# A change to a kernel

A Trainium2 kernel in raw Bass for eight cores. Each change is traced through the code before it is run; then its result is given, and at the end why.

## The inputs

From the reference program:

~~~python
kernel_name = 'mk_prb_d1_jaxref_1024_72dfa4'
~~~

The reference program's inputs, by name, type and shape, before any split over the cores:

~~~text
L0_attn_x: float32 [4, 4096, 1024]
L0_attn_qkv_w: float32 [1024, 3072]
L0_attn_qkv_b: float32 [3072]
L0_attn_rq_w: float32 [1024, 256]
L0_attn_rq_b: float32 [256]
L0_attn_rkv_w: float32 [1024, 512]
L0_attn_rkv_b: float32 [512]
L0_attn_rout_w: float32 [256, 1024]
L0_attn_rout_b: float32 [1024]
L0_attn_out_w: float32 [1024, 1024]
L0_attn_out_b: float32 [1024]
L0_attn_gl_w: float32 [64, 1]
L0_attn_gr_w: float32 [64, 1]
L0_ffn_w_gate: float32 [4096, 1024]
L0_ffn_w_up: float32 [4096, 1024]
L0_ffn_w_down: float32 [1024, 4096]
~~~

## The kernel

This version passes the check below. Parts that the changes do not touch are left out, as marked.

~~~python
import numpy as np
import ml_dtypes
from contextlib import ExitStack
import concourse.bass as bass
import concourse.mybir as mybir
from concourse.bass_utils import run_bass_kernel_spmd
from concourse.alu_op_type import AluOpType as Alu
F32 = mybir.dt.float32
BF16 = mybir.dt.bfloat16
F16 = mybir.dt.float16
I16 = mybir.dt.int16
FP8 = mybir.dt.float8e4
AFT = mybir.ActivationFunctionType
AX = mybir.AxisListType
D = 1024
S = 4096
B = 4
NH = 16
HD = 64
WIN = 128
LD = 256
LH = 4
NLAT = 64
INNER = 4096
T = 2048
NT = 16
NEG = -1.0e9
C_H = 12609024.0
H_OFF = 1536.0
EPS = 1e-5
ARENA0 = 23552
ARENA_CAP = 229376
NXB = 9
def build_nc():
    nc = bass.Bass("TRN2", target_bir_lowering=False)
    def din(name, shape, dt=F32):
        return nc.dram_tensor(name, list(shape), dt, kind="ExternalInput").ap()
# ... lines 38 to 53 left out
    outb_in = din("outb_in", [128, D])
    glgr_in = din("glgr_in", [128, 2, HD])
    identb_in = din("identb_in", [128, 128], BF16)
    identh_in = din("identh_in", [128, 128], F16)
# ... lines 58 to 61 left out
    y = nc.dram_tensor("y", [T, D], F32, kind="ExternalOutput").ap()
    xq_scr = nc.dram_tensor("xq_scr", [NT, 128, D], BF16, kind="Internal").ap()
    attn_scr = nc.dram_tensor("attn_scr", [NT, 128, D], F32, kind="Internal").ap()
    def nbytes(shape, dt):
        size = 1 if dt == FP8 else 2 if dt in (BF16, F16) else 4
        return int(np.prod(shape[1:])) * size
    def AT(name, shape, dt, off):
        assert off % 32 == 0, (name, off)
        assert off + nbytes(shape, dt) <= ARENA_CAP - ARENA0, name
        t = nc.alloc_sbuf_tensor_at(name, list(shape), dt, offset=ARENA0 + off)
        return t.ap()
    cursor = [0]
    def NEXT(name, shape, dt):
        off = cursor[0]
        cursor[0] = (off + nbytes(shape, dt) + 31) // 32 * 32
        return AT(name, shape, dt, off)
    identb = NEXT("identb", [128, 128], BF16)
    identh = NEXT("identh", [128, 128], F16)
    sxr = NEXT("sxr", [128, NT], F32)
    gsc = NEXT("gsc", [128, NT], F32)
    usc = NEXT("usc", [128, NT], F32)
    wsc = NEXT("wsc", [128, 8], F32)
    absS = NEXT("absS", [128, 96], F32)
    stt = NEXT("stt", [128, 4], F32)
    wrow = NEXT("wrow", [128, 4], F32)
    onesf = NEXT("onesf", [128, 130], F32)
    am = NEXT("am", [128, 1], F32)
    t1 = NEXT("t1", [128, 1], F32)
    t3 = NEXT("t3", [128, 1], F32)
    hmax = NEXT("hmax", [128, 128], F32)
    sh_t = NEXT("sh_t", [128, 4], F32)
    dsc_t = NEXT("dsc_t", [128, 4], F32)
    F0 = cursor[0]
    lmask_t = NEXT("lmask_t", [128, 3, 128], BF16)
    latmask_t = NEXT("latmask_t", [128, 16, 64], BF16)
    bins = NEXT("bins", [128, 2], F32)
    qkb = NEXT("qkb", [128, 16], F32)
    rqb = NEXT("rqb", [128, 2], F32)
    rkvb = NEXT("rkvb", [128, 4], F32)
    vb = NEXT("vb", [128, D], F32)
    routb = NEXT("routb", [128, D], F32)
    glgr = NEXT("glgr", [128, 2, HD], F32)
    bvg = NEXT("bvg", [128, NH], F32)
    rbg = NEXT("rbg", [128, NH], F32)
    XN = NEXT("XN", [128, 17, 8, 128], BF16)
    Wqkv = NEXT("Wqkv", [128, 8, 3 * D], BF16)
    Wrq = NEXT("Wrq", [128, 8, LD], BF16)
    Wvg = NEXT("Wvg", [128, 8, NH], BF16)
    Wout = NEXT("Wout", [128, 8, D], BF16)
    RVO = NEXT("RVO", [128, 2, D], BF16)
    RVOg = NEXT("RVOg", [128, 2, NH], BF16)
    ROLL0 = cursor[0]
    q_fm = NEXT("q_fm", [128, 2, 8, 128], BF16)
    rq_fm = NEXT("rq_fm", [128, 2, 128], BF16)
    rkz = NEXT("rkz", [128, 2, 2, 64], BF16)
    k_fm = NEXT("k_fm", [128, 3, 8, 128], BF16)
    vext = NEXT("vext", [128, 3, NH, 66], BF16)
    P = NEXT("P", [128, 2, 4, 256], BF16)
    PT = NEXT("PT", [128, 2, 8, 128], BF16)
    lsf = NEXT("lsf", [128, 4, 64], F32)
    lpb = NEXT("lpb", [128, 256], BF16)
    lpT = NEXT("lpT", [128, 2, 128], BF16)
    slabA = NEXT("slabA", [128, 4, 1024], F32)
    ROLL1 = cursor[0]
    AVs = NEXT("AVs", [128, NH, 66], F32)
    rem = NEXT("rem", [128, D], F32)
    m1 = NEXT("m1", [128, D], BF16)
    m2 = NEXT("m2", [128, D], BF16)
    mixT = NEXT("mixT", [128, 8, 128], BF16)
    OB0 = cursor[0]
    obuf = NEXT("obuf", [128, 2, D], F32)
    XR0 = cursor[0]
    xres = NEXT("xres", [128, 2, D], F32)
    smax = NEXT("smax", [128, 2, 4], F32)
    lm = NEXT("lm", [128, 4], F32)
    lr = NEXT("lr", [128, 4], F32)
    rs = NEXT("rs", [128, NH], F32)
    zt = NEXT("zt", [128, NH], F32)
    et = NEXT("et", [128, NH], F32)
    ga = NEXT("ga", [128, NH], F32)
    gb = NEXT("gb", [128, NH], F32)
    rgl = NEXT("rgl", [128, NH], F32)
    bst = NEXT("bst", [128, 5, 2, 6], F32)
    mvv = NEXT("mvv", [128, 2, 5, 2], F32)
    ve = NEXT("ve", [128, 2, 5], F32)
    sd = NEXT("sd", [128, 2, 5], F32)
    r0 = NEXT("r0", [128, 5], F32)
    tt = NEXT("tt", [128, 5], F32)
    rr = NEXT("rr", [128, 2, 5], F32)
    nm = NEXT("nm", [128, 2, 5], F32)
    amx = NEXT("amx", [128, 5], F32)
    amn = NEXT("amn", [128, 5], F32)
    sq = NEXT("sq", [128, 2, 5], F32)
    xb = AT("xb", [128, NXB, D], F32, ROLL0)
    xnb = AT("xnb", [128, 3, D], BF16, ROLL0 + 4096 * NXB)
    assert ROLL0 + 4096 * NXB + 6144 <= ROLL1
    xqt = AT("xqt", [128, 4, D], BF16, XR0)
    wtmp = AT("wtmp", [128, NH, HD], F32, ROLL1)
    rkvw = AT("rkvw", [128, 8, 2 * LD], BF16, OB0)
    CX0 = OB0 - 3 * 2048 - 4096
    Wrout = AT("Wrout", [128, 2, D], BF16, CX0)
    pooled = AT("pooled", [128, D], BF16, CX0 + 4096)
    pooledT = AT("pooledT", [128, 8, 64], BF16, CX0 + 6144)
    rvz = AT("rvz", [128, 2, 2, 64], BF16, CX0 + 8192)
    poolz = AT("poolz", [128, 196], BF16, CX0 + 8192 + 512)
    WG = AT("WG", [128, 8, INNER], FP8, F0)
    WU = AT("WU", [128, 8, INNER], FP8, F0 + 32768)
    WD = AT("WD", [128, 32, D], FP8, F0 + 65536)
    H = AT("H", [128, 3, INNER], F32, F0 + 98304)
    XQ = AT("XQ", [128, 4, 8, 128], BF16, F0 + 147456)
    slab = AT("slab", [128, 4, 2048], F32, F0 + 155648)
    xh = AT("xh", [128, 2, 32, 128], BF16, F0 + 155648)
    atl = AT("atl", [128, 2, D], F32, F0 + 172032)
    yb = AT("yb", [128, 2, D], F32, F0 + 180224)
    sg_sb = AT("sg_sb", [128, 2, 512], F32, F0 + 188416)
    outb = AT("outb", [128, D], F32, F0 + 192512)
    psum = nc.alloc_psum_tensor("psum", [128, 4096], F32).ap()
    pb = [psum[:, 512 * i:512 * i + 512] for i in range(8)]
    pd = psum[:, 2048:3072]
    es = ExitStack()
    def sem(name):
        return es.enter_context(nc.semaphore(name))
    def sem2(name):
        return [sem(name + "0"), sem(name + "1")]
    pe_done = sem("pe_done")
    act_done = sem("act_done")
    dve_done = sem("dve_done")
    pool_done = sem("pool_done")
    def stage_start(e, n):
        e.wait_ge(pe_done, n)
        e.wait_ge(act_done, n)
        e.wait_ge(dve_done, n)
        e.wait_ge(pool_done, n)
    def stage_end(e, own):
        e.drain().then_inc(own, 1)
    x_in = [sem("x_in%d" % i) for i in range(NXB)]
    const_in = sem("const_in")
    ident_in = sem("ident_in")
    ln_step = sem("ln_step")
    ve_ready = sem("ve_ready")
    mean_ready = sem("mean_ready")
    sd_ready = sem("sd_ready")
    rr_ready = sem("rr_ready")
    z_ready = sem("z_ready")
    sq_ready = sem("sq_ready")
    xn_ready = sem("xn_ready")
    xr_ready = sem("xr_ready")
    xn_used = sem("xn_used")
    xt_mm = sem("xt_mm")
    xqt_mm = sem("xqt_mm")
    x_evac = sem("x_evac")
    xq_evac = sem("xq_evac")
    xq_out = [sem("xq_out%d" % i) for i in range(4)]
    ones_ready = sem("ones_ready")
    wv_in = sem("wv_in")
    wq_in = sem("wq_in")
    gd_step = sem("gd_step")
    GROUPS = [list(range(0, 5))] + [list(range(a, a + 4))
                                    for a in range(5, 33, 4)]
    NG = len(GROUPS)
    def x_src(j):
        if j == 0:
            return x_halo[:, :]
        if j <= NT:
            return x_own[128 * (j - 1):128 * j, :]
        return x_other[128 * (j - 17):128 * (j - 16), :]
    def is_own(j):
        return 1 <= j <= NT
    def sp_ln(e):
        e.dma_start(out=identb[:, :], in_=identb_in[:, :]).then_inc(ident_in, 16)
        e.dma_start(out=identh[:, :], in_=identh_in[:, :]).then_inc(ident_in, 16)
        e.dma_start(out=poolz[:, :], in_=poolz_in[:, :]).then_inc(ident_in, 16)
        for j in range(33):
# ... lines 235 to 246 left out
            if j == 8:
                for dst, src in [
                    (lmask_t[:, :, :], lmask[:, :, :]),
                    (latmask_t[:, :, :], latmask[:, :, :]),
# ... lines 251 to 254 left out
                ]:
                    e.dma_start(out=dst, in_=src).then_inc(const_in, 16)
    def dve_ln(e):
        n = 0
# ... lines 259 to 261 left out
        for g, js in enumerate(GROUPS):
# ... lines 263 to 278 left out
            e.tensor_scalar(out=ve[:, b, 0:m], in0=mvv[:, b, 0:m, 1],
                            scalar1=EPS, scalar2=None,
                            op0=Alu.add).then_inc(ve_ready, 1)
            for k in own:
                e.tensor_scalar(out=xb[:, js[k] % NXB, :],
# ... lines 284 to 298 left out
            e.tensor_scalar(out=tt[:, 0:m], in0=tt[:, 0:m], scalar1=-0.5,
                            scalar2=1.5, op0=Alu.mult,
                            op1=Alu.add).then_inc(ln_step, 1)
            n += 1
            e.wait_ge(ln_step, n)
# ... lines 304 to 312 left out
            if own:
                lo, hi = own[0], own[-1] + 1
                t0 = js[lo] - 1
                for k in range(lo, hi):
                    e.wait_ge(z_ready, js[k])
                    inst = e.reduce_max(amx[:, k:k + 1],
                                        xb[:, js[k] % NXB, :], axis=AX.X,
                                        apply_absolute_value=True)
                inst.then_inc(ln_step, 1)
                n += 1
# ... lines 323 to 345 left out
        def x_copy(j):
            e.wait_ge(xt_mm, j + 1)
            e.copy(XN[:, j, :, :].rearrange("p a n -> p (a n)"),
                   pb[j % 4].bitcast(BF16)).then_inc(x_evac, 1)
        def xq_copy(i):
            e.wait_ge(xqt_mm, i + 1)
            if i >= 4:
                e.wait_ge(xq_out[i % 4], 16 * (i // 4))
            e.activation(out=xqt[:, i % 4, :], in_=pb[6 + i % 2].bitcast(F16),
                         func=AFT.Copy, bias=-H_OFF).then_inc(xq_evac, 1)
# ... lines 356 to 391 left out
    def pe_ln(e):
        e.wait_ge(ident_in, 48)
        for g, js in enumerate(GROUPS):
            for j in js:
                e.wait_ge(xn_ready, j + 1)
                if j <= NT:
# ... lines 398 to 400 left out
                    for c in range(8):
                        sl = slice(128 * c, 128 * c + 128)
                        inst = e.transpose(bank[:, sl], xnb[:, j % 3, sl],
                                           identb[:, :])
                    inst.then_inc(xt_mm, 1)
                if j == 0:
# ... lines 407 to 428 left out
    def pool_ln(e):
# ... lines 430 to 445 left out
        for r in range(10):
            if r < 8:
                row, dst = Wqkv[:, r, 2048:3072], Wvg[:, r, :]
            else:
                row, dst = (vb, routb)[r - 8][:, :], (bvg, rbg)[r - 8][:, :]
            if n:
                e.wait_ge(gd_step, n)
            e.tensor_tensor(
                out=wtmp[:, :, :],
                in0=row.rearrange("p (h d) -> p h d", h=NH),
                in1=glgr[:, 1 if r == 9 else 0, :].unsqueeze(1).broadcast_to(
                    [128, NH, HD]), op=Alu.mult).then_inc(gd_step, 1)
            n += 1
            for w in (32, 16, 8, 4, 2, 1):
                e.wait_ge(gd_step, n)
                out = wtmp[:, :, 0:w] if w > 1 else dst.unsqueeze(2)
                e.tensor_tensor(out=out, in0=wtmp[:, :, 0:w],
                                in1=wtmp[:, :, w:2 * w],
                                op=Alu.add).then_inc(gd_step, 1)
                n += 1
        e.wait_ge(wq_in, 16 * 6)
# ... lines 467 to 508 left out
    e_gate = sem("e_gate")
    m1_done = sem("m1_done")
    m2_done = sem("m2_done")
    mt_mm = sem("mt_mm")
    mt_evac = sem("mt_evac")
    o_mm = sem("o_mm")
    o_evac = sem("o_evac")
    o_out = sem2("o_out")
    def s_view(p):
        return psum[:, 1024 * p:1024 * p + 1024].rearrange(
            "p (b h j) -> p h b j", b=2, h=4)
# ... lines 520 to 535 left out
    def pe_attn(e):
        def qk_chunk(bank, col, half, j):
            for oc in range(4):
                c0 = col + 512 * half + 128 * oc
                for kk in range(8):
                    inst = e.matmul(bank[:, 128 * oc:128 * oc + 128],
                                    Wqkv[:, kk, c0:c0 + 128], XN[:, j, kk, :],
                                    start=(kk == 0), stop=(kk == 7))
            return inst
        def v_chunk(bank, half, j):
            c0 = 2048 + 512 * half
            for kk in range(8):
                inst = e.matmul(bank[:, :], XN[:, j, kk, :],
                                Wqkv[:, kk, c0:c0 + 512],
                                start=(kk == 0), stop=(kk == 7))
            return inst
        def vgate_chunk(bank, j):
            for kk in range(8):
                inst = e.matmul(bank[:, 256:272], XN[:, j, kk, :],
                                Wvg[:, kk, :], start=(kk == 0),
                                stop=(kk == 7))
            return inst
        def rq_chunk(bank, j):
            for oc in range(2):
                for kk in range(8):
                    inst = e.matmul(bank[:, 128 * oc:128 * oc + 128],
                                    Wrq[:, kk, 128 * oc:128 * oc + 128],
                                    XN[:, j, kk, :], start=(kk == 0),
                                    stop=(kk == 7))
            return inst
        def scores(t, hh):
            for p in range(2):
                e.matmul(pb[2 * p][:, :], identb[:, :],
                         lmask_t[:, 0, :].unsqueeze(1).broadcast_to(
                             [128, 4, 128]), start=True, stop=False)
                e.matmul(pb[2 * p + 1][:, :], identb[:, :],
                         lmask_t[:, 2 if t == 0 else 1, :].unsqueeze(
                             1).broadcast_to([128, 4, 128]),
                         start=True, stop=False)
            for i in range(4):
                oc = 4 * hh + i
                sl = slice(128 * i, 128 * i + 128)
                for kc in range(2):
                    for p in range(2):
                        rows = slice(64 * p, 64 * p + 64)
                        inst = e.matmul(pb[2 * p + kc][:, sl],
                                        q_fm[rows, t % 2, oc, :],
                                        k_fm[rows, (t + 1 - kc) % 3, oc, :],
                                        start=False, stop=(i == 3))
            inst.then_inc(s_mm, 1)
        def p_turn(t, g):
            bank = pb[4].bitcast(BF16)
            for i in range(4):
                for kc in range(2):
                    o = 128 * (2 * i + kc)
                    inst = e.transpose(bank[:, o:o + 128],
                                       P[:, g % 2, i, 128 * kc:128 * kc + 128],
                                       identb[:, :])
            inst.then_inc(t_mm, 1)
        def values(t, g):
            for i in range(4):
                h = 8 * (g // 2) + 2 * i + g % 2
                for kc in range(2):
                    inst = e.matmul(pb[5][:, 66 * i:66 * i + 66],
                                    PT[:, g % 2, 2 * i + kc, :],
                                    vext[:, (t + 1 - kc) % 3, h, :],
                                    start=(kc == 0), stop=(kc == 1))
            inst.then_inc(a_mm, 1)
        def remote(half):
            for pair in range(2):
                inst = e.matmul(pb[6 + half][:, :], lpT[:, pair, :],
                                RVO[:, pair, 512 * half:512 * half + 512],
                                start=(pair == 0), stop=(pair == 1))
            inst.then_inc(r_mm, 1)
# ... lines 610 to 614 left out
        for c in range(8):
            inst = e.transpose(bank[:, 64 * c:64 * c + 64],
                               pooled[0:64, 128 * c:128 * c + 128],
                               identb[0:64, 0:64])
        inst.then_inc(pl_tr, 1)
        e.wait_ge(k_evac, 1)
# ... lines 621 to 638 left out
        for pair in range(2):
            for half in range(2):
                inst = e.matmul(pb[2 * pair + half][:, :], rvz[:, pair, :, :],
                                Wrout[:, pair, 512 * half:512 * half + 512],
                                start=True, stop=True)
        inst.then_inc(rvo_mm, 1)
        e.wait_ge(k_evac, 3)
        qk_chunk(pb[7], 0, 0, 1).then_inc(q_mm, 1)
        e.wait_ge(k_evac, 4)
        qk_chunk(pb[6], 0, 1, 1).then_inc(q_mm, 1)
        e.wait_ge(q_evac, 1)
        v_chunk(pb[7], 0, 1).then_inc(v_mm, 1)
        e.wait_ge(q_evac, 2)
        v_chunk(pb[6], 1, 1).then_inc(v_mm, 1)
        e.wait_ge(v_evac, 3)
        rq_chunk(pb[7], 1)
        vgate_chunk(pb[7], 1).then_inc(rq_mm, 1)
        for t in range(NT + 1):
            now = t < NT
            nxt = t + 1 < NT
            prev = t >= 1
            if now:
                e.wait_ge(q_evac, 2 * t + 2)
                e.wait_ge(k_evac, 2 * t + 4)
                if prev:
                    e.wait_ge(ex_done, 4 * t)
                else:
                    e.wait_ge(rvo_ready, 1)
                scores(t, 0)
                e.wait_ge(rq_evac, t + 2)
                e.wait_ge(v_evac, 2 * t + 4)
                e.wait_ge(r_evac, 2 * t)
                e.matmul(pb[6][:, 0:256], identb[:, :],
                         latmask_t[:, t, :].unsqueeze(1).broadcast_to(
                             [128, 4, 64]), start=True, stop=False)
                for oc in range(2):
                    inst = e.matmul(pb[6][:, 128 * oc:128 * oc + 128],
                                    rq_fm[:, oc, :], rkz[:, oc, :, :],
                                    start=False, stop=(oc == 1))
                inst.then_inc(ls_mm, 1)
            if nxt:
                qk_chunk(pb[7], 1024, 0, t + 2).then_inc(k_mm, 1)
                e.wait_ge(lsub, t + 1)
                qk_chunk(pb[6], 1024, 1, t + 2).then_inc(k_mm, 1)
            if now:
                e.wait_ge(ex_done, 4 * t + 1)
                e.wait_ge(pt_evac, 4 * t)
                p_turn(t, 0)
            if nxt:
                e.wait_ge(k_evac, 2 * t + 5)
                qk_chunk(pb[7], 0, 0, t + 2).then_inc(q_mm, 1)
            if now:
                e.wait_ge(ex_done, 4 * t + 2)
                e.wait_ge(pt_evac, 4 * t + 1)
                p_turn(t, 1)
                e.wait_ge(a_evac, 4 * t)
                values(t, 0)
                scores(t, 1)
            if prev:
                e.wait_ge(m1_done, t)
                e.wait_ge(m2_done, t)
                for half in range(2):
                    if half == 0 and nxt:
                        e.wait_ge(k_evac, 2 * t + 6)
                    elif half == 0 and now:
                        e.wait_ge(lsub, t + 1)
                    elif half == 0:
                        e.wait_ge(r_evac, 2 * t)
                    elif nxt:
                        e.wait_ge(q_evac, 2 * t + 3)
                    else:
                        e.wait_ge(rq_evac, t + 2)
                    for c in range(4):
                        f = slice(512 * half + 128 * c,
                                  512 * half + 128 * c + 128)
                        dst = pb[6 + half][:, 128 * c:128 * c + 128]
                        e.matmul(dst, m1[:, f], identb[:, :],
                                 start=True, stop=False)
                        inst = e.matmul(dst, m2[:, f], identb[:, :],
                                        start=False, stop=True)
                    inst.then_inc(mt_mm, 1)
            if now:
                e.wait_ge(pt_evac, 4 * t + 2)
                e.wait_ge(a_evac, 4 * t + 1)
                values(t, 1)
                e.wait_ge(lnorm, t + 1)
                bank = pb[4].bitcast(BF16)
                e.transpose(bank[:, 0:128], lpb[:, 0:128], identb[:, :])
                e.transpose(bank[:, 128:256], lpb[:, 128:256],
                            identb[:, :]).then_inc(lt_mm, 1)
            if nxt:
                if prev:
                    e.wait_ge(mt_evac, 2 * t - 1)
                else:
                    e.wait_ge(k_evac, 2 * t + 6)
                qk_chunk(pb[6], 0, 1, t + 2).then_inc(q_mm, 1)
            if prev:
                e.wait_ge(mt_evac, 2 * t)
                for half in range(2):
                    if half == 1 and nxt:
                        e.wait_ge(q_evac, 2 * t + 4)
                    for kk in range(8):
                        inst = e.matmul(pb[7 - half][:, :], mixT[:, kk, :],
                                        Wout[:, kk,
                                             512 * half:512 * half + 512],
                                        start=(kk == 0), stop=(kk == 7))
                    inst.then_inc(o_mm, 1)
            if now:
                e.wait_ge(ex_done, 4 * t + 3)
                e.wait_ge(lt_evac, t + 1)
                p_turn(t, 2)
            if nxt:
                if prev:
                    e.wait_ge(o_evac, 2 * t - 1)
                else:
                    e.wait_ge(q_evac, 2 * t + 3)
                v_chunk(pb[7], 0, t + 2).then_inc(v_mm, 1)
            if now:
                if prev:
                    e.wait_ge(o_evac, 2 * t)
                else:
                    e.wait_ge(q_evac, 2 * t + 4)
                remote(0)
                e.wait_ge(ex_done, 4 * t + 4)
                e.wait_ge(pt_evac, 4 * t + 3)
                p_turn(t, 3)
                e.wait_ge(a_evac, 4 * t + 2)
                values(t, 2)
                if nxt:
                    e.wait_ge(v_evac, 2 * t + 5)
                else:
                    e.wait_ge(o_evac, 2 * t - 1)
                remote(1)
            if nxt:
                e.wait_ge(r_evac, 2 * t + 1)
                v_chunk(pb[6], 1, t + 2).then_inc(v_mm, 1)
            if now:
                e.wait_ge(pt_evac, 4 * t + 4)
                e.wait_ge(a_evac, 4 * t + 3)
                values(t, 3)
# ... lines 779 to 788 left out
        e.matmul(pb[4][0:1, 0:3], onesf[:, 0:1], stt[:, 0:3],
                 start=True, stop=True).then_inc(abs_tot, 1)
        e.wait_ge(abs_row, 1)
        e.matmul(pb[5][:, 0:3], onesf[0:1, 1:129], wrow[0:1, 0:3],
                 start=True, stop=True).then_inc(abs_tot, 1)
    def dve_attn(e):
        def k_copy(bank, half, j):
            e.wait_ge(k_mm, 2 * j + half + 1)
            e.tensor_tensor(
                out=k_fm[:, j % 3, 4 * half:4 * half + 4, :],
                in0=bank.rearrange("p (a n) -> p a n", a=4),
                in1=qkb[:, 8 + 4 * half:12 + 4 * half].unsqueeze(
                    2).broadcast_to([128, 4, 128]),
                op=Alu.add).then_inc(k_evac, 1)
        def q_copy(bank, half, t):
            e.wait_ge(q_mm, 2 * t + half + 1)
            e.scalar_tensor_tensor(
                out=q_fm[:, t % 2, 4 * half:4 * half + 4, :],
                in0=bank.rearrange("p (a n) -> p a n", a=4), scalar=0.125,
                in1=qkb[:, 4 * half:4 * half + 4].unsqueeze(
                    2).broadcast_to([128, 4, 128]),
                op0=Alu.mult, op1=Alu.add).then_inc(q_evac, 1)
        def v_copy(bank, half, j):
            e.wait_ge(v_mm, 2 * j + half + 1)
            sl = slice(512 * half, 512 * half + 512)
            e.tensor_tensor(
                out=vext[:, j % 3, 8 * half:8 * half + 8, 0:64],
                in0=bank.rearrange("p (h d) -> p h d", h=8),
                in1=vb[:, sl].rearrange("p (h d) -> p h d", h=8),
                op=Alu.add).then_inc(v_evac, 1)
        def rq_copy(bank, n, j, q, g):
            e.wait_ge(rq_mm, n + 1)
            last = None
            if j is not None:
                last = e.tensor_tensor(out=vext[:, j % 3, :, 65],
                                       in0=bank[:, 256:272], in1=bvg[:, :],
                                       op=Alu.add)
            if g:
                last = e.tensor_tensor(out=rgl[:, :], in0=bank[:, 272:288],
                                       in1=rbg[:, :], op=Alu.add)
            if q:
                last = e.scalar_tensor_tensor(
                    out=rq_fm[:, :, :],
                    in0=bank[:, 0:256].rearrange("p (a n) -> p a n", a=2),
                    scalar=0.125, in1=rqb[:, :].unsqueeze(2).broadcast_to(
                        [128, 2, 128]), op0=Alu.mult, op1=Alu.add)
            last.then_inc(rq_evac, 1)
        def row_max(t, g):
            e.wait_ge(s_mm, 2 * t + g // 2 + 1)
            e.tensor_reduce(out=smax[:, g % 2, :], in_=s_view(g % 2),
                            axis=AX.XY, op=Alu.max,
                            negate=True).then_inc(mx_done, 1)
        def pt_copy(t, g):
            e.wait_ge(t_mm, 4 * t + g + 1)
            if 4 * t + g >= 2:
                e.wait_ge(a_mm, 4 * t + g - 1)
            e.tensor_copy(PT[:, g % 2, :, :].rearrange("p a n -> p (a n)"),
                          pb[4].bitcast(BF16)).then_inc(pt_evac, 1)
# ... lines 847 to 850 left out
        for half in range(2):
# ... lines 852 to 865 left out
        for oc in range(2):
            for p in range(2):
                rows = slice(64 * p, 64 * p + 64)
                e.tensor_scalar(out=rkz[rows, oc, p, :],
                                in0=pb[5][rows, 64 * oc:64 * oc + 64],
                                scalar1=rkvb[rows, oc:oc + 1], scalar2=None,
                                op0=Alu.add)
                inst = e.tensor_scalar(
                    out=rvz[rows, oc, p, :],
                    in0=pb[5][rows, 128 + 64 * oc:192 + 64 * oc],
                    scalar1=rkvb[rows, 2 + oc:3 + oc], scalar2=None,
                    op0=Alu.add)
        inst.then_inc(rkz_ready, 1)
        rq_copy(pb[6], 0, 0, False, False)
        k_copy(pb[7], 0, 1)
        k_copy(pb[6], 1, 1)
# ... lines 882 to 884 left out
        v_copy(pb[6], 1, 1)
        rq_copy(pb[7], 1, 1, True, False)
        e.wait_ge(rvo_ready, 1)
        for pair in range(2):
            if pair:
                e.wait_ge(rvo_step, 3)
            e.tensor_tensor(
                out=obuf[:, 0, :].rearrange("p (h d) -> p h d", h=NH),
                in0=RVO[:, pair, :].rearrange("p (h d) -> p h d", h=NH),
                in1=glgr[:, 1, :].unsqueeze(1).broadcast_to([128, NH, HD]),
                op=Alu.mult).then_inc(rvo_step, 1)
            e.wait_ge(rvo_step, 3 * pair + 1)
            e.tensor_reduce(
                out=zt[:, :],
                in_=obuf[:, 0, :].rearrange("p (h d) -> p h d", h=NH),
                axis=AX.X, op=Alu.add).then_inc(rvo_step, 1)
            e.wait_ge(rvo_step, 3 * pair + 2)
            e.tensor_copy(RVOg[:, pair, :], zt[:, :]).then_inc(rvo_step, 1)
        def o_copy(half, k):
            e.wait_ge(o_mm, 2 * k + half + 1)
            sl = slice(512 * half, 512 * half + 512)
            e.tensor_tensor(out=obuf[:, k % 2, sl], in0=pb[7 - half][:, :],
                            in1=xres[:, k % 2, sl],
                            op=Alu.add).then_inc(o_evac, 1)
        def r_copy(half, t):
            e.wait_ge(r_mm, 2 * t + half + 1)
            sl = slice(512 * half, 512 * half + 512)
            e.tensor_tensor(out=rem[:, sl], in0=pb[6 + half][:, :],
                            in1=routb[:, sl], op=Alu.add).then_inc(r_evac, 1)
        gs = 0
        for t in range(NT + 1):
            now = t < NT
            nxt = t + 1 < NT
            prev = t >= 1
            if prev:
                e.wait_ge(a_evac, 4 * t)
                e.reciprocal(out=rs[:, :],
                             in_=AVs[:, :, 64]).then_inc(gstep, 1)
                gs += 1
                e.wait_ge(gstep, gs)
                if t == 1:
                    e.tensor_scalar(out=rs[:, :], in0=rs[:, :],
                                    scalar1=bins[:, 0:1], scalar2=None,
                                    op0=Alu.mult).then_inc(gstep, 1)
                    gs += 1
                    e.wait_ge(gstep, gs)
                e.tensor_tensor(out=zt[:, :], in0=AVs[:, :, 65], in1=rs[:, :],
                                op=Alu.mult).then_inc(gstep, 1)
                gs += 1
                e.wait_ge(gstep, gs)
                e.tensor_tensor(out=zt[:, :], in0=zt[:, :], in1=rgl[:, :],
                                op=Alu.add).then_inc(z_gate, 1)
            if now:
                row_max(t, 0)
            if prev:
                e.wait_ge(e_gate, t)
                e.tensor_scalar(out=et[:, :], in0=et[:, :], scalar1=1.0,
                                scalar2=None, op0=Alu.add).then_inc(gstep, 1)
                gs += 1
                e.wait_ge(gstep, gs)
                e.reciprocal(out=zt[:, :], in_=et[:, :]).then_inc(gstep, 1)
                gs += 1
                e.wait_ge(gstep, gs)
                e.tensor_scalar(out=gb[:, :], in0=zt[:, :], scalar1=-1.0,
                                scalar2=1.0, op0=Alu.mult, op1=Alu.add)
                e.tensor_tensor(out=ga[:, :], in0=zt[:, :], in1=rs[:, :],
                                op=Alu.mult).then_inc(gstep, 1)
                gs += 1
            if now:
                e.wait_ge(ls_mm, t + 1)
                lsc = pb[6][:, 0:256].rearrange("p (h l) -> p h l", h=4)
                e.tensor_reduce(out=lm[:, :], in_=lsc, axis=AX.X,
                                op=Alu.max).then_inc(lmx_done, 1)
                e.wait_ge(lmx_done, t + 1)
                e.tensor_tensor(out=lsf[:, :, :], in0=lsc,
                                in1=lm[:, :].unsqueeze(2).broadcast_to(
                                    [128, 4, 64]),
                                op=Alu.subtract).then_inc(lsub, 1)
                row_max(t, 1)
            if nxt:
                k_copy(pb[7], 0, t + 2)
            if prev:
                e.wait_ge(gstep, gs)
                if t >= 2:
                    e.wait_ge(mt_mm, 2 * (t - 1))
                e.tensor_tensor(
                    out=m1[:, :].rearrange("p (h d) -> p h d", h=NH),
                    in0=AVs[:, :, 0:64], in1=ga[:, :].unsqueeze(
                        2).broadcast_to([128, NH, HD]),
                    op=Alu.mult).then_inc(m1_done, 1)
            if now:
                pt_copy(t, 0)
            if prev:
                e.tensor_tensor(
                    out=m2[:, :].rearrange("p (h d) -> p h d", h=NH),
                    in0=rem[:, :].rearrange("p (h d) -> p h d", h=NH),
                    in1=gb[:, :].unsqueeze(2).broadcast_to([128, NH, HD]),
                    op=Alu.mult).then_inc(m2_done, 1)
            if nxt:
                k_copy(pb[6], 1, t + 2)
                q_copy(pb[7], 0, t + 1)
            if now:
                pt_copy(t, 1)
                e.wait_ge(lexp, t + 1)
                e.reduce_sum(lr[:, :], lsf[:, :, :],
                             axis=AX.X).then_inc(lstep, 1)
                e.wait_ge(lstep, 2 * t + 1)
                e.reciprocal(out=lm[:, :], in_=lr[:, :]).then_inc(lstep, 1)
                e.wait_ge(lstep, 2 * t + 2)
                if t == 0:
                    e.tensor_scalar(out=lm[:, :], in0=lm[:, :],
                                    scalar1=bins[:, 1:2], scalar2=None,
                                    op0=Alu.mult).then_inc(gstep, 1)
                    gs += 1
                    e.wait_ge(gstep, gs)
                else:
                    e.wait_ge(lt_mm, t)
                e.tensor_tensor(
                    out=lpb[:, :].rearrange("p (h l) -> p h l", h=4),
                    in0=lsf[:, :, :], in1=lm[:, :].unsqueeze(2).broadcast_to(
                        [128, 4, 64]), op=Alu.mult).then_inc(lnorm, 1)
                row_max(t, 2)
                row_max(t, 3)
                e.wait_ge(lt_mm, t + 1)
                if prev:
                    e.wait_ge(rq_mm, t + 2)
                e.tensor_copy(lpT[:, :, :].rearrange("p a n -> p (a n)"),
                              pb[4].bitcast(BF16)[:, 0:256]
                              ).then_inc(lt_evac, 1)
            if nxt:
                q_copy(pb[6], 1, t + 1)
            if prev:
                k = t - 1
                e.wait_ge(xr_in[k % 2], 16 * (k // 2 + 1))
                if k >= 2:
                    e.wait_ge(o_out[k % 2], 16 * (k // 2))
                o_copy(0, k)
                o_copy(1, k)
            if now:
                pt_copy(t, 2)
            if nxt:
                v_copy(pb[7], 0, t + 2)
            if now:
                r_copy(0, t)
                pt_copy(t, 3)
                r_copy(1, t)
            if nxt:
                v_copy(pb[6], 1, t + 2)
            if now:
                rq_copy(pb[7], t + 2, t + 2 if nxt else None, nxt, True)
        e.wait_ge(abs_done, 96)
        e.reduce_sum(stt[:, 0:1], absS[:, 0:32], axis=AX.X)
        e.reduce_sum(stt[:, 1:2], absS[:, 32:64], axis=AX.X)
        e.reduce_sum(stt[:, 2:3], absS[:, 64:96],
                     axis=AX.X).then_inc(abs_sum, 1)
        e.wait_ge(abs_tot, 1)
        e.tensor_copy(wrow[0:1, 0:3], pb[4][0:1, 0:3]).then_inc(abs_row, 1)
        e.wait_ge(abs_tot, 2)
        e.tensor_scalar(out=wsc[:, 3:6], in0=pb[5][:, 0:3],
                        scalar1=1.0 / (D * INNER), scalar2=1e-5,
                        op0=Alu.mult, op1=Alu.max).then_inc(gstep, 1)
        gs += 1
        e.wait_ge(gstep, gs)
        e.reciprocal(out=wsc[:, 0:3], in_=wsc[:, 3:6])
        e.tensor_scalar(out=gsc[:, :], in0=sxr[:, :], scalar1=wsc[:, 3:4],
                        scalar2=None, op0=Alu.mult)
        e.tensor_scalar(out=usc[:, :], in0=sxr[:, :], scalar1=wsc[:, 4:5],
                        scalar2=None, op0=Alu.mult)
    def act_attn(e):
        def slab_sum(idx):
            e.wait_ge(ab_in[idx % 4], 16 * (idx // 4 + 1))
            e.activation(out=slabA[:, idx % 4, :], in_=slabA[:, idx % 4, :],
                         func=AFT.Abs,
                         accum_out=absS[:, idx:idx + 1]).then_inc(abs_done, 1)
        def exps(t, g):
            n = 4 * t + g
            e.wait_ge(mx_done, n + 1)
            if n >= 2:
                e.wait_ge(t_mm, n - 1)
            for i in range(4):
                inst = e.activation(
                    out=P[:, g % 2, i, :].rearrange("p (b j) -> p b j", b=2),
                    in_=s_view(g % 2)[:, i, :, :], func=AFT.Exp,
                    bias=smax[:, g % 2, i:i + 1], scale=1.0)
            inst.then_inc(ex_done, 1)
        def values_copy(t, g):
            e.wait_ge(a_mm, 4 * t + g + 1)
            if g == 0 and t >= 1:
                e.wait_ge(m1_done, t)
            h0 = 8 * (g // 2) + g % 2
            e.copy(AVs[:, h0:h0 + 7:2, :],
                   pb[5][:, 0:264].rearrange("p (i c) -> p i c", i=4)
                   ).then_inc(a_evac, 1)
        e.wait_ge(rvo_mm, 1)
        for b in range(4):
            inst = e.copy(RVO[:, b // 2, 512 * (b % 2):512 * (b % 2) + 512],
                          pb[b][:, :])
        inst.then_inc(rvo_ready, 1)
        for t in range(NT + 1):
            now = t < NT
            prev = t >= 1
            if prev:
                e.wait_ge(z_gate, t)
                e.activation(out=et[:, :], in_=zt[:, :], func=AFT.Exp,
                             scale=-1.0).then_inc(e_gate, 1)
            if now:
                exps(t, 0)
                e.wait_ge(lsub, t + 1)
                e.activation(out=lsf[:, :, :], in_=lsf[:, :, :],
                             func=AFT.Exp).then_inc(lexp, 1)
                exps(t, 1)
                slab_sum(6 * t)
                values_copy(t, 0)
            if prev:
                for half in range(2):
                    e.wait_ge(mt_mm, 2 * t - 1 + half)
                    if half == 0 and t >= 2:
                        e.wait_ge(o_mm, 2 * (t - 1))
                    e.copy(mixT[:, 4 * half:4 * half + 4, :].rearrange(
                        "p a n -> p (a n)"),
                        pb[6 + half][:, :]).then_inc(mt_evac, 1)
            if now:
                values_copy(t, 1)
                exps(t, 2)
                exps(t, 3)
                slab_sum(6 * t + 1)
                slab_sum(6 * t + 2)
                slab_sum(6 * t + 3)
                values_copy(t, 2)
                slab_sum(6 * t + 4)
                values_copy(t, 3)
                slab_sum(6 * t + 5)
    def pool_attn(e):
        for s in range(3):
            e.memset(vext[:, s, :, 64:65], 1.0)
        e.memset(rkz[:, :, :, :], 0.0)
        e.memset(rvz[:, :, :, :], 0.0).then_inc(init_ready, 1)
        for k in range(NT):
            e.wait_ge(o_evac, 2 * k + 2)
            e.dma_start(out=attn_scr[k, :, :],
                        in_=obuf[:, k % 2, :]).then_inc(o_out[k % 2], 16)
        e.wait_ge(o_out[0], 16 * 8)
        e.wait_ge(o_out[1], 16 * 8)
    GRP = 3
    slab_in = [sem("slab_in%d" % i) for i in range(4)]
    slab_round = sem("slab_round")
    slab_clip = sem("slab_clip")
    xqf_in = [sem("xqf_in%d" % i) for i in range(4)]
    ht_mm = sem("ht_mm")
    ht_evac = sem("ht_evac")
    g_mm = sem("g_mm")
    u_mm = sem("u_mm")
    silu_ready = sem("silu_ready")
    h_ready = sem("h_ready")
    hmax_ready = sem("hmax_ready")
    hs_step = sem("hs_step")
    hs_ready = sem("hs_ready")
    hround = sem("hround")
    d_mm = sem("d_mm")
    fin_in = sem2("fin_in")
    fin_done = sem("fin_done")
    fin_bias = sem("fin_bias")
    outb_ready = sem("outb_ready")
    y_out = sem2("y_out")
    def gu_no(t, nt):
        return GRP * nt + t if t < GRP else 8 * t + nt
    def ht_no(t, g):
        return 4 * t + g
    def slab_ints(idx):
        return slab[:, idx % 4, :].bitcast(I16).rearrange(
            "p (n two) -> p n two", two=2)[:, :, 0]
    def sp_ffn(e):
        e.dma_start(out=outb[:, :], in_=outb_in[:, :]).then_inc(outb_ready, 16)
        for t in range(4):
            e.dma_start(out=XQ[:, t, :, :].rearrange("p a n -> p (a n)"),
                        in_=xq_scr[t, :, :]).then_inc(xqf_in[t], 16)
        for idx in range(48):
            mat, sl = divmod(idx, 32)
            if mat == 0:
                nt, piece = divmod(sl, 4)
                src = (wg_l, wu_l)[piece // 2][2 * nt + piece % 2, :, :]
# ... lines 1166 to 1184 left out
        def round_slab(idx):
            mat = 2 if idx >= 32 else (idx % 4) // 2
            e.wait_ge(slab_in[idx % 4], 16 * (idx // 4 + 1))
            e.activation(out=slab_ints(idx), in_=slab[:, idx % 4, :],
                         func=AFT.Copy,
                         scale=wsc[:, mat:mat + 1]).then_inc(slab_round, 1)
        def silu(t, nt):
            i = gu_no(t, nt)
            e.wait_ge(g_mm, i + 1)
            if i >= 2:
                e.wait_ge(h_ready, i - 1)
            e.activation(out=sg_sb[:, i % 2, :], in_=pb[i % 2][:, :],
                         func=AFT.Silu,
                         scale=gsc[:, t:t + 1]).then_inc(silu_ready, 1)
        def round_h(t):
            e.wait_ge(hs_ready, t + 1)
            for g in range(4):
                hp = H[:, t % 3, 1024 * g:1024 * g + 1024]
                e.activation(out=hp, in_=hp, func=AFT.Copy,
                             scale=sh_t[:, t % 4:t % 4 + 1],
                             bias=C_H).then_inc(hround, 1)
# ... lines 1206 to 1222 left out
    def dve_ffn(e):
        def clip_slab(idx):
            e.wait_ge(slab_round, idx + 1)
            ints = slab_ints(idx)
            if idx < 32:
                nt, piece = divmod(idx, 4)
                k0 = 4 * (piece % 2)
                dst = (WG, WU)[piece // 2][:, k0:k0 + 4,
                                           512 * nt:512 * nt + 512]
                ints = ints.rearrange("p (a n) -> p a n", a=4)
            else:
                dst = WD[:, 2 * (idx - 32):2 * (idx - 32) + 2, :]
                ints = ints.rearrange("p (a n) -> p a n", a=2)
            e.tensor_scalar(out=dst, in0=ints, scalar1=1.0, scalar2=-1.0,
                            op0=Alu.min, op1=Alu.max,
                            saturate=False).then_inc(slab_clip, 1)
        def evac_h(t, g):
            n = ht_no(t, g)
            e.wait_ge(ht_mm, n + 1)
            if g == 0 and t >= 2:
                e.wait_ge(d_mm, t - 1)
            e.tensor_scalar(
                out=xh[:, t % 2, 8 * g:8 * g + 8, :].rearrange(
                    "p a n -> p (a n)"),
                in0=pb[6 + n % 2].bitcast(F16), scalar1=H_OFF, scalar2=None,
                op0=Alu.subtract).then_inc(ht_evac, 1)
        def gated(t, nt):
            i = gu_no(t, nt)
            hp = H[:, t % 3, 512 * nt:512 * nt + 512]
            e.wait_ge(silu_ready, i + 1)
            e.wait_ge(u_mm, i + 1)
            e.scalar_tensor_tensor(
                out=hp, in0=pb[2 + i % 2][:, :], scalar=usc[:, t:t + 1],
                in1=sg_sb[:, i % 2, :], op0=Alu.mult,
                op1=Alu.mult).then_inc(h_ready, 1)
            e.wait_ge(h_ready, i + 1)
            e.reduce_max(hmax[:, 8 * t + nt:8 * t + nt + 1], hp, axis=AX.X,
                         apply_absolute_value=True).then_inc(hmax_ready, 1)
        def scales(t):
            e.wait_ge(hmax_ready, gu_no(t, 7) + 1)
# ... lines 1263 to 1276 left out
        def final(k):
            e.wait_ge(d_mm, k + 1)
            e.wait_ge(fin_bias, k + 1)
            if k >= 2:
                e.wait_ge(y_out[k % 2], 16 * (k // 2))
            e.scalar_tensor_tensor(
                out=yb[:, k % 2, :], in0=pd[:, :],
                scalar=dsc_t[:, k % 4:k % 4 + 1], in1=atl[:, k % 2, :],
                op0=Alu.mult, op1=Alu.add).then_inc(fin_done, 1)
        for idx in range(4):
            clip_slab(idx)
# ... lines 1288 to 1339 left out
        def down(k):
            e.wait_ge(ht_evac, ht_no(k, 3) + 1)
            if k >= 1:
                e.wait_ge(fin_done, k)
            for kc in range(32):
                e.matmul(pd[:, 0:512], xh[:, k % 2, kc, :], WD[:, kc, 0:512],
                         start=(kc == 0), stop=(kc == 31))
                inst = e.matmul(pd[:, 512:1024], xh[:, k % 2, kc, :],
                                WD[:, kc, 512:1024],
                                start=(kc == 0), stop=(kc == 31))
            inst.then_inc(d_mm, 1)
# ... lines 1351 to 1371 left out
    def pool_ffn(e):
        e.wait_ge(outb_ready, 16)
        for k in range(NT):
            e.wait_ge(fin_in[k % 2], 16 * (k // 2 + 1))
            e.tensor_tensor(out=atl[:, k % 2, :], in0=atl[:, k % 2, :],
                            in1=outb[:, :], op=Alu.add).then_inc(fin_bias, 1)
            e.wait_ge(fin_done, k + 1)
            e.dma_start(out=y[128 * k:128 * k + 128, :],
                        in_=yb[:, k % 2, :]).then_inc(y_out[k % 2], 16)
        e.wait_ge(y_out[0], 16 * 8)
        e.wait_ge(y_out[1], 16 * 8)
    def sync_program(e):
        sp_ln(e)
        stage_start(e, 1)
        sp_attn(e)
        stage_start(e, 2)
        sp_ffn(e)
    def vector_program(e):
        dve_ln(e)
        stage_end(e, dve_done)
        stage_start(e, 1)
        dve_attn(e)
        stage_end(e, dve_done)
        stage_start(e, 2)
        dve_ffn(e)
    def scalar_program(e):
        act_ln(e)
        stage_end(e, act_done)
        stage_start(e, 1)
        act_attn(e)
        stage_end(e, act_done)
        stage_start(e, 2)
        act_ffn(e)
    def tensor_program(e):
        pe_ln(e)
        stage_end(e, pe_done)
        stage_start(e, 1)
        pe_attn(e)
        stage_end(e, pe_done)
        stage_start(e, 2)
        pe_ffn(e)
    def gpsimd_program(e):
        pool_ln(e)
        stage_end(e, pool_done)
        stage_start(e, 1)
        pool_attn(e)
        stage_end(e, pool_done)
        stage_start(e, 2)
        pool_ffn(e)
# ... lines 1421 to 1432 left out
    before = np.where(c >= r, 0.0, NEG)
# ... lines 1434 to 1450 left out
def _build_inputs(inputs):
# ... lines 1452 to 1468 left out
    def gate_up_slabs(m):
        t = m.T.reshape(2, 4, 128, 8, 512).transpose(3, 0, 2, 1, 4)
        return np.ascontiguousarray(t).reshape(16, 128, 2048)
# ... lines 1472 to 1476 left out
    def rows(b):
        return np.ascontiguousarray(np.broadcast_to(b, (128, b.size)))
    def columns(b):
        return np.ascontiguousarray(b.reshape(-1, 128).T)
    glgr = np.ascontiguousarray(np.broadcast_to(
        np.stack([gl_w[:, 0], gr_w[:, 0]]), (128, 2, 64)))
    identb = np.eye(128, dtype=f).astype(ml_dtypes.bfloat16)
    identh = np.eye(128, dtype=np.float16)
    poolz = np.zeros((128, 196), f)
# ... lines 1486 to 1488 left out
    shared = dict(qkv_w=qkv_w, rq_w=rq_w, rkv_w=rkv_w, rout_w=rout_w,
# ... lines 1490 to 1492 left out
                  routb_in=rows(rout_b), outb_in=rows(out_b),
                  glgr_in=glgr, identb_in=identb, identh_in=identh,
                  poolz_in=poolz)
    in_maps = []
    for core in range(8):
# ... lines 1498 to 1513 left out
def kernel(**inputs):
    in_maps = _build_inputs(inputs)
    if _nc_cache[0] is None:
        _nc_cache[0] = build_nc()
    nc = _nc_cache[0]
    res = run_bass_kernel_spmd(nc, in_maps, core_ids=list(range(8)))
    out = np.empty((B, S, D), np.float32)
    for core in range(8):
        b, h = core // 2, core % 2
        out[b, 2048 * h:2048 * h + 2048] = res.results[core]["y"]
    return out
~~~

## The check

Each version is built for the chip and then run in the instruction-level simulator with its race detector on. The run must end, and the outputs must be finite and agree with the reference within bounds. A version can fail by a data race, a semaphore race, a deadlock, NaN or inf, wrong values, a read of memory that it has not written, or a refusal by the build. The simulator fills memory that was never written with NaN and refuses most reads of bytes that still belong to an earlier tile.

## Change 1, to the kernel above

~~~diff
--- before.py
+++ after.py
@@ -126,7 +126,6 @@
     AVs = NEXT("AVs", [128, NH, 66], F32)
     rem = NEXT("rem", [128, D], F32)
     m1 = NEXT("m1", [128, D], BF16)
-    m2 = NEXT("m2", [128, D], BF16)
     mixT = NEXT("mixT", [128, 8, 128], BF16)
     OB0 = cursor[0]
     obuf = NEXT("obuf", [128, 2, D], F32)
@@ -158,7 +157,7 @@
     xqt = AT("xqt", [128, 4, D], BF16, XR0)
     wtmp = AT("wtmp", [128, NH, HD], F32, ROLL1)
     rkvw = AT("rkvw", [128, 8, 2 * LD], BF16, OB0)
-    CX0 = OB0 - 3 * 2048 - 4096
+    CX0 = OB0 - 2 * 2048 - 4096
     Wrout = AT("Wrout", [128, 2, D], BF16, CX0)
     pooled = AT("pooled", [128, D], BF16, CX0 + 4096)
     pooledT = AT("pooledT", [128, 8, 64], BF16, CX0 + 6144)
@@ -696,7 +695,6 @@
                 scores(t, 1)
             if prev:
                 e.wait_ge(m1_done, t)
-                e.wait_ge(m2_done, t)
                 for half in range(2):
                     if half == 0 and nxt:
                         e.wait_ge(k_evac, 2 * t + 6)
@@ -711,11 +709,9 @@
                     for c in range(4):
                         f = slice(512 * half + 128 * c,
                                   512 * half + 128 * c + 128)
-                        dst = pb[6 + half][:, 128 * c:128 * c + 128]
-                        e.matmul(dst, m1[:, f], identb[:, :],
-                                 start=True, stop=False)
-                        inst = e.matmul(dst, m2[:, f], identb[:, :],
-                                        start=False, stop=True)
+                        dst = pb[6 + half].bitcast(BF16)[
+                            :, 128 * c:128 * c + 128]
+                        inst = e.transpose(dst, m1[:, f], identb[:, :])
                     inst.then_inc(mt_mm, 1)
             if now:
                 e.wait_ge(pt_evac, 4 * t + 2)
@@ -965,21 +961,25 @@
                 k_copy(pb[7], 0, t + 2)
             if prev:
                 e.wait_ge(gstep, gs)
+                rem3 = rem[:, :].rearrange("p (h d) -> p h d", h=NH)
+                e.tensor_tensor(
+                    out=rem3, in0=rem3, in1=gb[:, :].unsqueeze(
+                        2).broadcast_to([128, NH, HD]),
+                    op=Alu.mult).then_inc(m2_done, 1)
+            if now:
+                pt_copy(t, 0)
+            if prev:
+                e.tensor_tensor(
+                    out=AVs[:, :, 0:64], in0=AVs[:, :, 0:64],
+                    in1=ga[:, :].unsqueeze(2).broadcast_to([128, NH, HD]),
+                    op=Alu.mult).then_inc(m2_done, 1)
+                e.wait_ge(m2_done, 2 * t)
                 if t >= 2:
                     e.wait_ge(mt_mm, 2 * (t - 1))
                 e.tensor_tensor(
                     out=m1[:, :].rearrange("p (h d) -> p h d", h=NH),
-                    in0=AVs[:, :, 0:64], in1=ga[:, :].unsqueeze(
-                        2).broadcast_to([128, NH, HD]),
-                    op=Alu.mult).then_inc(m1_done, 1)
-            if now:
-                pt_copy(t, 0)
-            if prev:
-                e.tensor_tensor(
-                    out=m2[:, :].rearrange("p (h d) -> p h d", h=NH),
-                    in0=rem[:, :].rearrange("p (h d) -> p h d", h=NH),
-                    in1=gb[:, :].unsqueeze(2).broadcast_to([128, NH, HD]),
-                    op=Alu.mult).then_inc(m2_done, 1)
+                    in0=AVs[:, :, 0:64], in1=rem3,
+                    op=Alu.add).then_inc(m1_done, 1)
             if nxt:
                 k_copy(pb[6], 1, t + 2)
                 q_copy(pb[7], 0, t + 1)
@@ -1102,7 +1102,8 @@
                         e.wait_ge(o_mm, 2 * (t - 1))
                     e.copy(mixT[:, 4 * half:4 * half + 4, :].rearrange(
                         "p a n -> p (a n)"),
-                        pb[6 + half][:, :]).then_inc(mt_evac, 1)
+                        pb[6 + half].bitcast(BF16)[:, 0:512]
+                        ).then_inc(mt_evac, 1)
             if now:
                 values_copy(t, 1)
                 exps(t, 2)
~~~

### Trace

1. The hunks, in diff order.
   - Allocation: `m2` (2048 bytes per partition) goes, so `mixT`, `OB0`, `obuf`, `XR0`, `xres` and the small tiles after them move down by 2048.
   - Aliases: `CX0 = OB0 - 2 * 2048 - 4096`. This moves `Wrout`, `pooled`, `pooledT`, `rvz` and `poolz` relative to `OB0`.
   - PE: the wait on `m2_done` goes. Two accumulating matmuls per chunk become one `e.transpose` of `m1` into a BF16 view of `pb[6 + half]`.
   - DVE: `rem` is scaled by `gb` in place, `AVs[:, :, 0:64]` is scaled by `ga` in place, and their sum is written to `m1`. `m2_done` now rises by two per trip.
   - ACT: the `mixT` copy reads `pb[6 + half].bitcast(BF16)[:, 0:512]`.

2. DVE counts. At t=1 the `rem` multiply takes `m2_done` to 1, the `AVs` multiply to 2, and `e.wait_ge(m2_done, 2 * t)` asks for 2. At t=8 the pair ends on 16 and the wait is 16. At t=16 it is 32 and 32; `now` is false there, so only `pt_copy(t, 0)` drops out between them. DVE is the only incrementer and the only waiter. The count is exact.

3. Could the in-place writes race with ACT or with later DVE work? `values_copy` with g=0 in trip t overwrites AVs heads only after `e.wait_ge(m1_done, t)`. The t-th `m1_done` comes from the add that reads the scaled `AVs`, so that read and the multiply before it are finished. On the front side, `e.wait_ge(a_evac, 4 * t)` precedes the multiply. For `rem`, `r_copy(0, t)` comes later on DVE, after the wait for 2t, and PE's `m1_done` wait, which the add that reads `rem` raises, precedes the `remote` matmuls that produce `r_mm`. The new operands are ordered.

4. Is `gb` ready for the `rem` multiply? `gb` is written without an increment, but the `ga` instruction behind it increments `gstep`, and `e.wait_ge(gstep, gs)` stands directly before the new multiply. Likewise `m1` is protected from its previous reader by `e.wait_ge(mt_mm, 2 * (t - 1))`: at t=2 it asks for 2, both halves of trip 1. Closed.

5. PE and ACT. The transpose takes BF16 `m1`, BF16 `identb`, and a BF16 output. Each 128-column chunk starts at 0, 256, 512 or 768 bytes in the bank, unit step and even length, which the Trainium skill (PSUM page) says lands each element at its own address. Four chunks fill BF16 columns 0 to 511, and ACT reads exactly `[:, 0:512]`, 512 elements into `mixT[:, 4 * half:4 * half + 4, :]`. `mt_mm` still rises once per half. Dropping the PE wait on `m2_done` is safe because `m1_done` follows both products.

6. The alias block in bytes, since `CX0` moved. Before the change, `rem`(4096) + `m1`(2048) + `m2`(2048) + `mixT`(2048) stood below `OB0`, so `CX0` was the start of `rem`, at `OB0 - 10240`. After it, `rem` + `m1` + `mixT` = 8192 and `CX0 = OB0 - 8192`, again the start of `rem`. So far the formula is consistent.

7. Do all five aliases still end below `OB0`?
   - `Wrout`: 0 to 4096, over `rem`.
   - `pooled`: 4096 to 6144, over `m1`.
   - `pooledT`: 8 * 64 * 2 = 1024, 6144 to 7168, inside `mixT`.
   - `rvz`: `CX0 + 8192`, which is now exactly `OB0`; 2 * 2 * 64 * 2 = 512 bytes, `OB0` to `OB0 + 512`.
   - `poolz`: `CX0 + 8704` = `OB0 + 512`; 196 * 2 = 392 bytes, to `OB0 + 904`.

   Formerly `rvz` sat at `OB0 - 2048` and `poolz` at `OB0 - 1536`, inside `mixT`. Now both lie past `OB0`.

8. What else lives at `OB0`? `rkvw = AT("rkvw", [128, 8, 2 * LD], BF16, OB0)`, 8 * 512 * 2 = 8192 bytes, plus `obuf` itself. So `rvz` is `rkvw[:, 0, 0:256]` and `poolz` is `rkvw[:, 0, 256:452]`. `rkvw` is the staged remote key/value weight, and its name and shape match the projection whose results DVE reads from `pb[5]` columns 0 to 255 into `rkz` and `rvz`. Its load and its matmuls are in omitted lines, so their waits cannot be quoted.

9. Is the overlap separated in time for `rvz`? `pool_attn` does `e.memset(rvz[:, :, :, :], 0.0).then_inc(init_ready, 1)` straight after `stage_start(e, 1)`, with no other wait. The printed PE order in the same stage is: transposes of `pooled`, then `e.wait_ge(k_evac, 1)`, then the omitted span, then the `rvz` by `Wrout` matmuls. The projection needs `pooledT`, which is made only in this stage, so the `rkvw` reads fall after the stage opens. Nothing on Pool's side waits for PE before the memset. It writes 512 bytes of `rkvw` kk=0 while PE is still ahead of its read.

10. Could an unseen line order these? Pool's memset cannot be made to wait for the PE read, because Pool's printed stream has no such wait. If PE waited for `init_ready` first, the memset would be ordered but would have zeroed `rkvw[:, 0, 0:256]`: the kk=0 term of the key half would be lost. If `rkvw` were loaded inside stage 1 after `init_ready`, the zeros in the off-head blocks of `rvz` would be lost. No ordering makes the two contents share the bytes. The ordinary case is an unordered write against a PE read, or against a DMA write.

11. `poolz` has the same trouble a stage earlier. `sp_ln` starts `e.dma_start(out=poolz[:, :], in_=poolz_in[:, :])` at the front, and its name and the `ident_in` count of 48 in `pe_ln` show it feeding PE in the LN stage. If `rkvw` is loaded in that stage, its DMA writes the same `OB0 + 512..904` bytes with poolz possibly still in use. The Trainium skill (DMA page) says two DMAs through the same engine are not ordered, so queue order does not separate them. Whether this is met depends on omitted lines.

12. `obuf` against `rvz`: DVE writes `obuf[:, 0, :]` after `e.wait_ge(rvo_ready, 1)`, which follows `rvo_mm` and therefore PE's last `rvz` read. That pair closes.

13. Weighing. The mixing rewrite holds in counts, layout and order. The fault is the shrunken scratch window: `rvz` and `poolz` slide into `rkvw`. The first forecast is a data race, between the Pool memset of `rvz` (or the `poolz`/`rkvw` DMAs) and the accesses to `rkvw`. Wrong values or a refused read rank second, if omitted waits happen to order the accesses.

Verdict before the run: it fails with a data race (chance of passing: 4 in 100).

### Result

The version failed with a data race.

~~~text
RaceCondition: Single-core race (core 0)
WRITE(rkvw_118) without proper synchronization with prior op WRITE(poolz_123) that updates ident_in to 48, but this WRITE only waited on ident_in >= 0. Both are SDMA packets (numbered per (queue, engine) ring, over the whole run, in the order their producers registered them): prior is packets on HWDGE queue of SP (qSPDynamicHW) engines 0,1,2,3,4,5,6,7,8,9,10,11,12,13,14,15 (#2 on engine 0); current is packets on SWDGE queue 0 (qPoolDynamic) engines 0,1,2,3,4,5,6,7,8,9,10,11,12,13,14,15 (#3 on engine 0): different DMA queues, and nothing but a waited semaphore orders packets across queues. Reme [cut]
Prior Instruction I-140 :  SP DMACopy out=[dt.bfloat16@poolz_123_set:[[196, 128], [1, 196]]] in=[dt.bfloat16@poolz_in_set:[[196, 128], [1, 196]]] queue=qSPDynamicHW mode=Copy oob_is_err=True cce_op=AluOpType.bypass single_packet=False ant_dge_precooked=True  update:S[ident_in]+=16
Current Instruction I-15075 :  PL DMACopy out=[dt.bfloat16@rkvw_118_set:[[4096, 128], [512, 8], [1, 512]]] in=[dt.float32@rkv_w_set:[[512, 128], [65536, 8], [1, 512]]] queue=qPoolDynamic mode=Copy oob_is_err=True cce_op=AluOpType.bypass single_packet=False ant_dge_precooked=False  update:S[wq_in]+=16
~~~

## Trying a fix

Steps 7 and 11 found this: I-140, the third ident_in load (48), writes poolz; I-15075 writes rkvw on the Pool queue, waiting on ident_in >= 0. The message is cut after "Reme". The repair must fit rvz and poolz in the 1024 bytes between pooledT and OB0.

~~~diff
--- before.py
+++ after.py
@@ -162,6 +162,6 @@
     pooled = AT("pooled", [128, D], BF16, CX0 + 4096)
     pooledT = AT("pooledT", [128, 8, 64], BF16, CX0 + 6144)
-    rvz = AT("rvz", [128, 2, 2, 64], BF16, CX0 + 8192)
-    poolz = AT("poolz", [128, 196], BF16, CX0 + 8192 + 512)
+    rvz = AT("rvz", [128, 2, 2, 64], BF16, CX0 + 7168)
+    poolz = AT("poolz", [128, 196], BF16, CX0 + 7168 + 512)
     WG = AT("WG", [128, 8, INNER], FP8, F0)
     WU = AT("WU", [128, 8, INNER], FP8, F0 + 32768)
~~~

rvz now spans CX0 + 7168 to 7680 and poolz 7680 to 8072, below OB0 at 8192 and clear of pooledT, which ends at 7168. Both starts are multiples of 32. All three lie in mixT, first written by ACT after mt_mm, behind PE's setup reads. The counts traced in steps 2 to 5 hold. The remaining risk is a left-out access to these aliases or a fault hidden in the mixing rewrite. Chance of passing: 90 in 100.

The patched version passed the check.

The run confirms that `rvz` and `poolz`, placed inside `mixT` behind `pooledT`, meet no reported race; the patched version was not run on a chip. This cures the fault by giving each its own bytes. It adds no wait and takes back no part of the change. The 1024 bytes behind `pooledT` were one choice, not a must: the fault asks only for bytes that no other live buffer uses. Moving `rvz` belongs to the same slip, but no run tested the two moved lines apart. The statement on the reads ahead of ACT's first write of `mixT` rests partly on left-out lines.

## Why change 1 failed

The deciding rule is the one the message states: only a waited semaphore orders DMA packets across queues. Two loads on different queues therefore need disjoint bytes or such a wait. After the change `poolz` began at `OB0 + 512`, inside `rkvw`. A wait on `ident_in` alone would order the two loads but would still let `rkvw` overwrite `poolz` before its last read. Before the change the bytes were disjoint: `CX0` was `OB0 - 10240`, so `poolz` ended at `OB0 - 1144`.

A chip could be harmed too (not run): by the Trainium skill (DMA page) only the completion semaphore orders such DMAs, and the printed Pool memset of `rvz` also hits `rkvw`.

The trace in hindsight. The forecast was right, and steps 6 to 8 decided it with the addresses. Step 11 named the reported pair as conditional; the result settles that nothing orders the `rkvw` load after the `poolz` load. Step 13 put the `rvz` memset ahead of it; the message names the DMA pair.

One false step, 10: "No ordering makes the two contents share the bytes". A memset held until PE's last `rkvw` read, and ordered ahead of DVE's fill of `rvz`, would let them share in turn; the printed Pool stream has no such wait.

Steps 8, 9 and 11 rested partly on left-out lines about where `rkvw` is loaded and read. The second overlap, `rvz` over `rkvw`, is absent from the patched version: `rvz` starts at `OB0 - 1024` and ends at `OB0 - 512`.

To carry over. When a change removes a buffer from an arena with hand-placed aliases, recompute the first and last byte of every alias based on the moved constant, and check each against what begins at the window's end, not only against the window's start.
